# A change to a kernel

A Trainium2 kernel in Tile for eight cores. Each change is traced through the code before it is run; then its result is given, and at the end why.

## The inputs

From the reference program:

~~~python
kernel_name = 'mk_xattn_ffn_d1_seqx_r4_aff8f9'
~~~

The reference program's inputs, by name, type and shape, before any split over the cores:

~~~text
x: bfloat16 [4, 512, 512]
ctx_1024: bfloat16 [4, 512, 256]
fside_BxSx2_0: bfloat16 [4, 512, 2]
L0_xattn_Wq: bfloat16 [512, 512]
L0_xattn_Wkv: bfloat16 [256, 1024]
L0_xattn_Wout: bfloat16 [512, 512]
L0_xattn_bout: bfloat16 [512]
L0_ffn_w_fc: bfloat16 [2048, 512]
L0_ffn_w_proj: bfloat16 [512, 2048]
~~~

## The kernel

This version passes the check below. Lines that stand in the diff are not repeated here, as marked.

~~~python
# ... lines 1 to 19 stand in the diff
    return {
        "x": (ab, "hbm", None),
        "ctx_1024": (ab, None, None),
        "fside_BxSx2_0": (ab, None, None),
        "L0_ffn_w_fc": (allc, None),
        "L0_ffn_w_proj": (None, allc),
    }
def kernel(tc, ins, outs):
    nc = tc.nc
    x_d = ins["x"]
    ctx_d = ins["ctx_1024"]
    pos_d = ins["fside_BxSx2_0"]
    wq_d, wkv_d = ins["L0_xattn_Wq"], ins["L0_xattn_Wkv"]
# ... lines 33 to 103 stand in the diff
                                op0=ALU.mult, op1=ALU.add)
        nc.vector.tensor_scalar(out=rnd[:], in0=rnd[:], scalar1=MAGIC, scalar2=TWO_PI,
                                op0=ALU.subtract, op1=ALU.mult)
# ... lines 107 to 204 stand in the diff
                                 rhs=wkv[:, k, 512:1024], start=(k == 0), stop=(k == 1))
# ... lines 206 to 225 stand in the diff
            nc.tensor.matmul(pg[:], lhsT=ones_f[:], rhs=tot[:], start=True, stop=True)
            nc.vector.tensor_scalar(out=gam[:], in0=pg[:], scalar1=1.0 / NW, scalar2=None, op0=ALU.mult)
            nc.vector.tensor_scalar(out=thr[:, 0:2], in0=gam[:], scalar1=EPS_IN, scalar2=0.5,
# ... lines 229 to 360 stand in the diff
            var = P2.tile([128, 2], F32, name="var")
# ... lines 362 to 414 stand in the diff
~~~

## The check

Each version is built for the chip and then run in the instruction-level simulator with its race detector on. The run must end, and the outputs must be finite and agree with the reference within bounds. A version can fail by a data race, a semaphore race, a deadlock, NaN or inf, wrong values, a read of memory that it has not written, or a refusal by the build. The simulator fills memory that was never written with NaN and refuses most reads of bytes that still belong to an earlier tile. Tile gives a tile its slot at its first write; tiles of one tag take their slots in the order in which the code first writes them, while other ready work may be reordered; a deadlock over slots is found when the kernel is built.

## Change 1, to the kernel above

~~~diff
--- before.py
+++ after.py
@@ -1,19 +1,24 @@
 import math
+from contextlib import ExitStack
 import concourse.bass as bass
-import concourse.tile as tile
 from concourse import mybir
 from concourse.masks import make_identity
 F32 = mybir.dt.float32
+I32 = mybir.dt.int32
 BF16 = mybir.dt.bfloat16
 ACT = mybir.ActivationFunctionType
 ALU = mybir.AluOpType
 AX = mybir.AxisListType
+ENG = mybir.EngineType
 GROUPS = [list(range(8))]
 EPS_OUT = 1e-5
 EPS_IN = 1e-6
 MAGIC = 12582912.0
 TWO_PI = 2.0 * math.pi
 NW = 2048 * 512
+RS_MAGIC = 1593771998.0
+RS_C1 = -1.621488275112609
+RS_C2 = -1.8898831439885622
 def input_shard_spec():
     ab = ("core_a", "core_b")
     allc = ("core_a", "core_b", "hbm")
@@ -33,71 +38,109 @@
     wo_d, bo_d = ins["L0_xattn_Wout"], ins["L0_xattn_bout"]
     wf_d, wp_d = ins["L0_ffn_w_fc"], ins["L0_ffn_w_proj"]
     out_d = outs[0]
-    from contextlib import ExitStack
     with ExitStack() as st:
         P1 = st.enter_context(tc.sbuf_pool(name="const", bufs=1))
         P2 = st.enter_context(tc.sbuf_pool(name="work", bufs=2))
-        P3 = st.enter_context(tc.sbuf_pool(name="pp", bufs=3))
+        P4 = st.enter_context(tc.sbuf_pool(name="pp", bufs=4))
         PS = st.enter_context(tc.psum_pool(name="ps_s", bufs=2))
-        PM = st.enter_context(tc.psum_pool(name="ps_m", bufs=3))
+        PM = st.enter_context(tc.psum_pool(name="ps_m", bufs=2))
         PA = st.enter_context(tc.psum_pool(name="ps_av", bufs=1))
+        x = P1.tile([128, 2, 512], BF16, name="x")
+        nc.sync.dma_start(out=x[:], in_=x_d[0, :, :].rearrange("(t p) d -> p t d", p=128))
+        wkv = P1.tile([128, 2, 1024], BF16, name="wkv")
+        wkv_v = wkv_d[:, :].rearrange("(k p) d -> p k d", p=128)
+        nc.scalar.dma_start(out=wkv[:, :, 0:512], in_=wkv_v[:, :, 0:512])
         ctx = P1.tile([128, 4, 256], BF16, name="ctx")
         nc.sync.dma_start(out=ctx[:], in_=ctx_d[0, :, :].rearrange("(t p) d -> p t d", p=128))
-        wkv = P1.tile([128, 2, 1024], BF16, name="wkv")
-        nc.scalar.dma_start(out=wkv[:], in_=wkv_d[:, :].rearrange("(k p) d -> p k d", p=128))
+        wq = P1.tile([128, 4, 512], BF16, name="wq")
+        nc.scalar.dma_start(out=wq[:], in_=wq_d[:, :].rearrange("(k p) d -> p k d", p=128))
         pos = P1.tile([128, 6, 2], BF16, name="pos")
         nc.sync.dma_start(out=pos[:, 0:4, :], in_=pos_d[0, :, :].rearrange("(t p) a -> p t a", p=128))
-        pid = nc.sync.partition_id()
+        pid = nc.gpsimd.partition_id()
         half_id = pid % 2
-        nc.sync.dma_start(
+        nc.gpsimd.dma_start(
             out=pos[:, 4:6, :],
             in_=pos_d[0, bass.ds(half_id * 256, 256), :].rearrange("(t p) a -> p t a", p=128),
         )
-        x = P1.tile([128, 2, 512], BF16, name="x")
-        nc.sync.dma_start(out=x[:], in_=x_d[0, :, :].rearrange("(t p) d -> p t d", p=128))
-        wq = P1.tile([128, 4, 512], BF16, name="wq")
-        nc.scalar.dma_start(out=wq[:], in_=wq_d[:, :].rearrange("(k p) d -> p k d", p=128))
         wf = P1.tile([128, 2, 512], BF16, name="wf")
         nc.sync.dma_start(out=wf[:], in_=wf_d[:, :].rearrange("(t p) d -> p t d", p=128))
         wp = P1.tile([128, 4, 256], BF16, name="wp")
         nc.sync.dma_start(out=wp[:], in_=wp_d[:, :].rearrange("(t p) d -> p t d", p=128))
+        nc.scalar.dma_start(out=wkv[:, :, 512:1024], in_=wkv_v[:, :, 512:1024])
         wo = P1.tile([128, 4, 512], BF16, name="wo")
         nc.sync.dma_start(out=wo[:], in_=wo_d[:, :].rearrange("(k p) d -> p k d", p=128))
         bo = P1.tile([128, 512], BF16, name="bo")
-        nc.sync.dma_start(out=bo[:], in_=bo_d[:].partition_broadcast(128))
+        nc.gpsimd.memset(bo[:], 0.0)
+        nc.sync.dma_start(out=bo[0:1, :], in_=bo_d[:].unsqueeze(0))
         ident = P1.tile([128, 128], BF16, name="ident")
         make_identity(nc, ident[:])
-        hmask = P1.tile([128, 8], F32, name="hmask")
+        freq = P1.tile([128, 2, 4], F32, name="freq")
+        for i in range(4):
+            nc.gpsimd.memset(freq[:, :, i:i + 1], 10000.0 ** (-i / 4.0))
+        eps1 = P1.tile([128, 1], F32, name="eps1")
+        nc.gpsimd.memset(eps1[:], EPS_OUT)
+        hmask = P1.tile([128, 4], F32, name="hmask")
         nc.gpsimd.memset(hmask[:], 0.0)
         for base in (0, 64):
-            m1 = P2.tile([128, 8], F32, name="hm")
+            m1 = P2.tile([128, 4], F32, name="hm")
             nc.gpsimd.memset(m1[:], 1.0)
             nc.gpsimd.affine_select(out=m1[:], in_=m1[:], compare_op=ALU.is_ge, fill=0.0,
-                                    base=-base, pattern=[[-8, 8]], channel_multiplier=1)
+                                    base=-base, pattern=[[-16, 4]], channel_multiplier=1)
             nc.gpsimd.affine_select(out=m1[:], in_=m1[:], compare_op=ALU.is_ge, fill=0.0,
-                                    base=base + 7, pattern=[[8, 8]], channel_multiplier=-1)
+                                    base=base + 15, pattern=[[16, 4]], channel_multiplier=-1)
             nc.gpsimd.tensor_tensor(out=hmask[:], in0=hmask[:], in1=m1[:], op=ALU.add)
         ones_f = P1.tile([128, 128], F32, name="ones_f")
         nc.gpsimd.memset(ones_f[:], 1.0)
         ones_b = P1.tile([128, 128], BF16, name="ones_b")
         nc.gpsimd.memset(ones_b[:], 1.0)
-        eps1 = P1.tile([128, 1], F32, name="eps1")
-        nc.gpsimd.memset(eps1[:], EPS_OUT)
-        eps2 = P1.tile([128, 1], F32, name="eps2")
-        nc.gpsimd.memset(eps2[:], EPS_IN * EPS_OUT)
-        eps3 = P1.tile([128, 1], F32, name="eps3")
-        nc.gpsimd.memset(eps3[:], EPS_IN)
-        freq = P1.tile([128, 2, 4], F32, name="freq")
-        for i in range(4):
-            nc.gpsimd.memset(freq[:, :, i:i + 1], 10000.0 ** (-i / 4.0))
         v1 = P1.tile([128, 4, 32, 17], BF16, name="v1")
         nc.gpsimd.memset(v1[:, :, :, 16:17], 1.0)
+        st.enter_context(tc.manual_schedule(engines={ENG.PE, ENG.Activation, ENG.DVE}))
+        xT = P1.tile([128, 4, 256], BF16, name="xT")
+        ctxT = P1.tile([128, 2, 512], BF16, name="ctxT")
+        kT = P1.tile([128, 4, 512], BF16, name="kT")
+        qbd = [P1.tile([128, 4, 4, 128], BF16, name=f"qbd{t}") for t in range(2)]
+        rstd1 = P1.tile([128, 2], F32, name="rstd1")
+        tab = P1.tile([128, 6, 2, 2, 8], BF16, name="tab")
+        def rsqrt(v, n):
+            i1 = P2.tile([128, n], I32, name="rs_i")
+            nc.vector.tensor_scalar(out=i1[:], in0=v.bitcast(I32), scalar1=1, scalar2=None,
+                                    op0=ALU.logical_shift_right)
+            z = P2.tile([128, n], I32, name="rs_z")
+            nc.vector.tensor_scalar(out=z[:], in0=i1[:], scalar1=-1.0, scalar2=RS_MAGIC,
+                                    op0=ALU.mult, op1=ALU.add)
+            zf = z[:].bitcast(F32)
+            for i, cst in enumerate((RS_C1, RS_C2)):
+                t = P2.tile([128, n], F32, name=f"rs_t{i}")
+                nc.vector.scalar_tensor_tensor(out=t[:], in0=zf, scalar=v, in1=zf, op0=ALU.mult, op1=ALU.mult)
+                zn = P2.tile([128, n], F32, name=f"rs_n{i}")
+                nc.vector.scalar_tensor_tensor(out=zn[:], in0=t[:], scalar=cst, in1=zf, op0=ALU.add, op1=ALU.mult)
+                zf = zn[:]
+            return zn
+        mv = P1.tile([128, 2, 2], F32, name="mv")
+        xc = P1.tile([128, 2, 512], BF16, name="xc")
+        for t in range(2):
+            s6 = P2.tile([128, 6], F32, name="s6")
+            nc.vector.bn_stats(out=s6[:], in_=x[:, t, :])
+            nc.vector.bn_aggr(out=mv[:, t, :], in_=s6[:])
+            nc.vector.tensor_scalar(out=xc[:, t, :], in0=x[:, t, :], scalar1=mv[:, t, 0:1], scalar2=None,
+                                    op0=ALU.subtract)
+        ptc = PM.tile([128, 2, 512], BF16, name="m")
+        for k in range(2):
+            for t in range(4):
+                nc.tensor.transpose(ptc[:, k, t * 128:(t + 1) * 128], ctx[:, t, k * 128:(k + 1) * 128], ident[:])
+        nc.scalar.activation(out=ctxT[:], in_=ptc[:], func=ACT.Copy)
+        ptx = PM.tile([128, 4, 256], BF16, name="m")
+        for t in range(2):
+            for k in range(4):
+                nc.tensor.transpose(ptx[:, k, t * 128:(t + 1) * 128], xc[:, t, k * 128:(k + 1) * 128], ident[:])
+            nc.vector.tensor_copy(out=xT[:, :, t * 128:(t + 1) * 128], in_=ptx[:, :, t * 128:(t + 1) * 128])
         ang = P1.tile([128, 6, 2, 8], F32, name="ang")
         nc.vector.tensor_tensor(
-            out=ang[:, :, 0, :].rearrange("p t (a i) -> p t a i", a=2),
+            out=ang[:, :, 1, :].rearrange("p t (a i) -> p t a i", a=2),
             in0=pos[:].unsqueeze(3).broadcast_to([128, 6, 2, 4]),
             in1=freq[:].unsqueeze(1).broadcast_to([128, 6, 2, 4]), op=ALU.mult)
-        nc.vector.tensor_scalar(out=ang[:, :, 1, :], in0=ang[:, :, 0, :], scalar1=math.pi / 2,
+        nc.vector.tensor_scalar(out=ang[:, :, 0, :], in0=ang[:, :, 1, :], scalar1=math.pi / 2,
                                 scalar2=None, op0=ALU.add)
         rnd = P1.tile([128, 6, 2, 8], F32, name="rnd")
         nc.vector.tensor_scalar(out=rnd[:], in0=ang[:], scalar1=1.0 / TWO_PI, scalar2=MAGIC,
@@ -107,98 +150,50 @@
         nc.vector.tensor_tensor(out=ang[:], in0=ang[:], in1=rnd[:], op=ALU.subtract)
         nc.vector.tensor_scalar(out=ang[:], in0=ang[:], scalar1=3.1415925, scalar2=-3.1415925,
                                 op0=ALU.min, op1=ALU.max)
-        trig = P1.tile([128, 6, 2, 8], BF16, name="trig")
-        nc.scalar.activation(out=trig[:], in_=ang[:], func=ACT.Sin)
-        tex8 = P1.tile([128, 6, 2, 2, 8, 8], BF16, name="tex8")
-        tb = trig[:].unsqueeze(3).broadcast_to([128, 6, 2, 8, 8])
-        for f in range(2):
+        nc.scalar.activation(out=tab[:, :, 0, :, :], in_=ang[:, :, 0, :].unsqueeze(2).broadcast_to([128, 6, 2, 8]),
+                             func=ACT.Sin)
+        nc.scalar.activation(out=tab[:, :, 1, 0, :], in_=ang[:, :, 1, :], func=ACT.Sin)
+        nc.scalar.activation(out=tab[:, :, 1, 1, :], in_=ang[:, :, 1, :], func=ACT.Sin, scale=-1.0)
+        nc.scalar.preload_act_table_set("natural_log_exp_and_others")
+        lv = P2.tile([128, 2], F32, name="lv")
+        nc.scalar.activation(out=lv[:], in_=mv[:, :, 1], func=ACT.Ln, bias=eps1[:])
+        nc.scalar.activation(out=rstd1[:], in_=lv[:], func=ACT.Exp, scale=-0.5)
+        def perm(w, k):
+            return w[:, k, 0:512].rearrange("p (h j u) -> p h u j", j=8, u=2)
+        def proj_k(dst, kt):
+            for k in range(2):
+                nc.tensor.matmul(dst, lhsT=ctxT[:, k, kt * 128:(kt + 1) * 128], rhs=perm(wkv, k),
+                                 start=(k == 0), stop=(k == 1))
+        def proj_q(dst, t):
+            for k in range(4):
+                nc.tensor.matmul(dst, lhsT=xT[:, k, t * 128:(t + 1) * 128], rhs=perm(wq, k),
+                                 start=(k == 0), stop=(k == 3))
+        def rope(src, t):
+            tt = P2.tile([128, 32, 2, 16], BF16, name="rope_t")
+            nc.vector.tensor_tensor(
+                out=tt[:], in0=src[:].rearrange("p (h d) -> p h d", d=16).unsqueeze(2).broadcast_to([128, 32, 2, 16]),
+                in1=tab[:, t, :, :, :].rearrange("p f u j -> p f (u j)").unsqueeze(1).broadcast_to([128, 32, 2, 16]),
+                op=ALU.mult)
+            r = P2.tile([128, 32, 2, 8], BF16, name="rope_r")
             for u in range(2):
-                dst, src = tex8[:, :, f, u, :, :], tb[:, :, f, :, :]
-                if f == 0 and u == 0:
-                    nc.vector.tensor_scalar(out=dst, in0=src, scalar1=-1.0, scalar2=None, op0=ALU.mult)
-                else:
-                    nc.vector.tensor_copy(out=dst, in_=src)
-        tabk = P1.tile([128, 2, 512], BF16, name="tabk")
-        tabq = P1.tile([128, 2, 256], BF16, name="tabq")
-        pt = PM.tile([128, 2, 512], BF16, name="m")
-        for f in range(2):
-            for t in range(4):
-                nc.tensor.transpose(pt[:, f, t * 128:(t + 1) * 128],
-                                    tex8[:, t, f, :, :, :].rearrange("p u h d -> p (u h d)"), ident[:])
-        nc.vector.tensor_copy(out=tabk[:], in_=pt[:])
-        pt = PM.tile([128, 2, 256], BF16, name="m")
-        for f in range(2):
-            for t in range(2):
-                nc.tensor.transpose(pt[:, f, t * 128:(t + 1) * 128],
-                                    tex8[:, 4 + t, f, :, :, :].rearrange("p u h d -> p (u h d)"), ident[:])
-        nc.vector.tensor_copy(out=tabq[:], in_=pt[:])
-        ctxT = P1.tile([128, 2, 512], BF16, name="ctxT")
-        pt = PM.tile([128, 2, 512], BF16, name="m")
-        for k in range(2):
-            for t in range(4):
-                nc.tensor.transpose(pt[:, k, t * 128:(t + 1) * 128],
-                                    ctx[:, t, k * 128:(k + 1) * 128], ident[:])
-        nc.vector.tensor_copy(out=ctxT[:], in_=pt[:])
-        def ln_stats(src, name, extra_scale, eps_t):
-            st_ = P2.tile([128, 6], F32, name=name + "_st")
-            nc.vector.bn_stats(out=st_[:], in_=src)
-            mv = P2.tile([128, 2], F32, name=name + "_mv")
-            nc.vector.bn_aggr(out=mv[:], in_=st_[:])
-            lv = P2.tile([128, 1], F32, name=name + "_lv")
-            nc.scalar.activation(out=lv[:], in_=mv[:, 1:2], func=ACT.Ln, scale=extra_scale, bias=eps_t[:])
-            rs = P2.tile([128, 1], F32, name=name + "_rs")
-            nc.scalar.activation(out=rs[:], in_=lv[:], func=ACT.Exp, scale=-0.5)
-            return mv, rs
-        xn = P1.tile([128, 2, 512], BF16, name="xn")
-        for t in range(2):
-            mv, rs = ln_stats(x[:, t, :], "ln1", 1.0, eps1)
-            nc.vector.tensor_scalar(out=xn[:, t, :], in0=x[:, t, :], scalar1=mv[:, 0:1],
-                                    scalar2=rs[:], op0=ALU.subtract, op1=ALU.mult)
-        xnT = P1.tile([128, 4, 256], BF16, name="xnT")
-        pt = PM.tile([128, 4, 256], BF16, name="m")
-        for k in range(4):
-            for t in range(2):
-                nc.tensor.transpose(pt[:, k, t * 128:(t + 1) * 128],
-                                    xn[:, t, k * 128:(k + 1) * 128], ident[:])
-        nc.vector.tensor_copy(out=xnT[:], in_=pt[:])
-        xb = P1.tile([128, 2, 512], F32, name="xb")
-        nc.gpsimd.tensor_tensor(out=xb[:], in0=x[:], in1=bo[:].unsqueeze(1).broadcast_to([128, 2, 512]),
-                                op=ALU.add)
-        def proj_pairs(dst, dst_sw, w, c, nk, rhs):
-            for k in range(nk):
-                wv = w[:, k, c * 128:(c + 1) * 128].rearrange("p (n u) -> p n u", u=2)
-                for d, flip in ((dst, 0), (dst_sw, 1)):
-                    for u in range(2):
-                        nc.tensor.matmul(d[u * 64:(u + 1) * 64, :], lhsT=wv[:, :, u ^ flip], rhs=rhs[:, k, :],
-                                         start=(k == 0), stop=(k == nk - 1), skip_group_check=True)
-        kT = [None] * 4
-        qbd = [None] * 4
-        def make_k(c):
-            pk = PM.tile([128, 512], F32, name="m")
-            pw = PM.tile([128, 512], F32, name="m")
-            proj_pairs(pk, pw, wkv, c, 2, ctxT)
-            t1 = P2.tile([128, 512], BF16, name="kt1")
-            nc.vector.tensor_tensor(out=t1[:], in0=pk[:], in1=tabk[:, 1, :], op=ALU.mult)
-            t2 = P2.tile([128, 512], BF16, name="kt2")
-            nc.vector.tensor_tensor(out=t2[:], in0=pw[:], in1=tabk[:, 0, :], op=ALU.mult)
-            kT[c] = P1.tile([128, 512], BF16, name=f"kT{c}")
-            nc.vector.tensor_tensor(out=kT[c][:], in0=t1[:], in1=t2[:], op=ALU.add)
-        def make_q(c):
-            pq = PM.tile([128, 256], F32, name="m")
-            pw = PM.tile([128, 256], F32, name="m")
-            proj_pairs(pq, pw, wq, c, 4, xnT)
-            t1 = P2.tile([128, 256], BF16, name="qt1")
-            nc.vector.tensor_tensor(out=t1[:], in0=pq[:], in1=tabq[:, 1, :], op=ALU.mult)
-            t2 = P2.tile([128, 256], BF16, name="qt2")
-            nc.vector.tensor_tensor(out=t2[:], in0=pw[:], in1=tabq[:, 0, :], op=ALU.mult)
-            qr = P2.tile([128, 256], BF16, name="qr")
-            nc.vector.tensor_tensor(out=qr[:], in0=t1[:], in1=t2[:], op=ALU.add)
-            qbd[c] = P1.tile([128, 2, 8, 128], BF16, name=f"qbd{c}")
-            for e in range(8):
-                nc.vector.tensor_scalar(out=qbd[c][:, :, e, :],
-                                        in0=qr[:].rearrange("p (a q) -> p a q", a=2),
-                                        scalar1=hmask[:, e:e + 1], scalar2=None, op0=ALU.mult)
-        def make_v(kt):
+                nc.vector.tensor_tensor(out=r[:, :, u, :], in0=tt[:, :, 0, 8 * u:8 * u + 8],
+                                        in1=tt[:, :, 1, 8 - 8 * u:16 - 8 * u], op=ALU.add)
+            return r
+        def transp4(r):
+            pt = PM.tile([128, 4, 128], BF16, name="m")
+            for c in range(4):
+                nc.tensor.transpose(pt[:, c, :], r[:, 8 * c:8 * c + 8, :, :].rearrange("p h u j -> p (h u j)"),
+                                    ident[:])
+            return pt
+        def q_masks(t, pt):
+            qt = P2.tile([128, 4, 128], BF16, name="qt")
+            nc.vector.tensor_copy(out=qt[:], in_=pt[:])
+            for e in range(4):
+                nc.vector.tensor_scalar(out=qbd[t][:, :, e, :], in0=qt[:], scalar1=hmask[:, e:e + 1], scalar2=None,
+                                        op0=ALU.mult)
+        def k_evac(kt, pt):
+            nc.vector.tensor_copy(out=kT[:, :, kt * 128:(kt + 1) * 128], in_=pt[:])
+        def v_make(kt):
             pv = PM.tile([128, 512], F32, name="m")
             for k in range(2):
                 nc.tensor.matmul(pv[:], lhsT=ctxT[:, k, kt * 128:(kt + 1) * 128],
@@ -206,20 +201,22 @@
             nc.vector.tensor_copy(out=v1[:, kt, :, 0:16], in_=pv[:].rearrange("p (h d) -> p h d", d=16))
         part = P1.tile([128, 2], F32, name="part")
         allpart = P1.tile([128, 8, 2], F32, name="allpart")
-        gath = P1.tile([128, 8, 2052], BF16, name="gath")
-        send = P1.tile([128, 2052], BF16, name="send")
+        sendf = P1.tile([128, 1024], BF16, name="sendf")
+        sendp = P1.tile([128, 1028], BF16, name="sendp")
+        gf = P1.tile([128, 8, 1024], BF16, name="gf")
+        gp = P1.tile([128, 8, 1028], BF16, name="gp")
+        gam = P1.tile([128, 2], F32, name="gam")
+        thr = P1.tile([128, 4], F32, name="thr")
+        tern = [None, None]
         def weights_a():
-            nc.vector.tensor_reduce(out=part[:, 0:1], in_=wf[:].rearrange("p t d -> p (t d)"), axis=AX.X,
-                                    op=ALU.add, apply_absolute_value=True)
-            nc.vector.tensor_reduce(out=part[:, 1:2], in_=wp[:].rearrange("p t d -> p (t d)"), axis=AX.X,
-                                    op=ALU.add, apply_absolute_value=True)
+            for i, w in enumerate((wf, wp)):
+                nc.vector.tensor_reduce(out=part[:, i:i + 1], in_=w[:].rearrange("p t d -> p (t d)"), axis=AX.X,
+                                        op=ALU.add, apply_absolute_value=True)
             with tc.collective(replica_groups=GROUPS, shared_outs=[allpart[:]], sems=1) as cc:
                 inc = cc.remote_dma_broadcast_einops(allpart[:], part[:], remote_sem=cc.sems[0],
                                                      repeat="R p f -> S p R f")
                 cc.wait_inc(cc.sems[0], inc, acquire=[allpart[:]])
-        gam = P1.tile([128, 2], F32, name="gam")
-        thr = P1.tile([128, 4], F32, name="thr")
-        def weights_b():
+        def weights_g():
             tot = P2.tile([128, 2], F32, name="tot")
             nc.vector.tensor_reduce(out=tot[:], in_=allpart[:].rearrange("p r f -> p f r"), axis=AX.X, op=ALU.add)
             pg = PM.tile([128, 2], F32, name="m")
@@ -229,132 +226,175 @@
                                     op0=ALU.add, op1=ALU.mult)
             nc.vector.tensor_scalar(out=thr[:, 2:4], in0=gam[:], scalar1=EPS_IN, scalar2=-0.5,
                                     op0=ALU.add, op1=ALU.mult)
-            tern = []
-            for i, w in enumerate((wf, wp)):
-                wv = w[:].rearrange("p t d -> p (t d)")
-                lo = P2.tile([128, 1024], BF16, name="tlo")
-                nc.vector.tensor_scalar(out=lo[:], in0=wv, scalar1=thr[:, 2 + i:3 + i], scalar2=None, op0=ALU.is_lt)
-                t = P1.tile([128, 1024], BF16, name=f"tern{i}")
-                nc.vector.scalar_tensor_tensor(out=t[:], in0=wv, scalar=thr[:, i:i + 1], in1=lo[:],
-                                               op0=ALU.is_gt, op1=ALU.subtract)
-                tern.append(t)
-            rsum = P2.tile([128, 4], F32, name="rsum")
-            nc.vector.tensor_reduce(out=rsum[:], in_=tern[1][:].rearrange("p (t d) -> p t d", t=4), axis=AX.X,
-                                    op=ALU.add)
-            nc.vector.tensor_copy(out=send[:, 2048:2052], in_=rsum[:])
+        def weights_t(i):
+            w = (wf, wp)[i]
+            wv = w[:].rearrange("p t d -> p (t d)")
+            lo = P2.tile([128, 1024], BF16, name="tlo")
+            nc.vector.tensor_scalar(out=lo[:], in0=wv, scalar1=thr[:, 2 + i:3 + i], scalar2=None, op0=ALU.is_lt)
+            hi = P2.tile([128, 1024], BF16, name="thi")
+            nc.vector.tensor_scalar(out=hi[:], in0=wv, scalar1=thr[:, i:i + 1], scalar2=None, op0=ALU.is_gt)
+            tern[i] = P1.tile([128, 1024], BF16, name=f"tern{i}")
+            nc.vector.tensor_tensor(out=tern[i][:], in0=hi[:], in1=lo[:], op=ALU.subtract)
+        def weights_f():
             pt = PM.tile([128, 4, 256], BF16, name="m")
             for k in range(4):
                 for t in range(2):
                     nc.tensor.transpose(pt[:, k, t * 128:(t + 1) * 128],
                                         tern[0][:, t * 512 + k * 128: t * 512 + (k + 1) * 128], ident[:])
-            nc.vector.tensor_copy(out=send[:, 0:1024], in_=pt[:].rearrange("p k h -> p (k h)"))
+            nc.vector.tensor_copy(out=sendf[:], in_=pt[:].rearrange("p k h -> p (k h)"))
+            with tc.collective(replica_groups=GROUPS, shared_outs=[gf[:]], sems=1) as cc:
+                inc = cc.remote_dma_broadcast_einops(gf[:], sendf[:], remote_sem=cc.sems[0],
+                                                     repeat="R p f -> S p R f")
+                cc.wait_inc(cc.sems[0], inc, acquire=[gf[:]])
+        def weights_p():
             pt = PM.tile([128, 2, 512], BF16, name="m")
             for mm in range(2):
                 for t in range(4):
                     nc.tensor.transpose(pt[:, mm, t * 128:(t + 1) * 128],
                                         tern[1][:, t * 256 + mm * 128: t * 256 + (mm + 1) * 128], ident[:])
-            nc.vector.tensor_copy(out=send[:, 1024:2048], in_=pt[:].rearrange("p k h -> p (k h)"))
-            with tc.collective(replica_groups=GROUPS, shared_outs=[gath[:]], sems=1) as cc:
-                inc = cc.remote_dma_broadcast_einops(gath[:], send[:], remote_sem=cc.sems[0],
+            nc.vector.tensor_copy(out=sendp[:, 0:1024], in_=pt[:].rearrange("p k h -> p (k h)"))
+            pr = PM.tile([128, 4], F32, name="m")
+            for t in range(4):
+                for mm in range(2):
+                    nc.tensor.matmul(pr[:, t:t + 1], lhsT=sendp[:, mm * 512 + t * 128:mm * 512 + (t + 1) * 128],
+                                     rhs=ones_b[:, 0:1], start=(mm == 0 and t == 0), stop=(mm == 1 and t == 3),
+                                     skip_group_check=True)
+            nc.vector.tensor_copy(out=sendp[:, 1024:1028], in_=pr[:])
+            with tc.collective(replica_groups=GROUPS, shared_outs=[gp[:]], sems=1) as cc:
+                inc = cc.remote_dma_broadcast_einops(gp[:], sendp[:], remote_sem=cc.sems[0],
                                                      repeat="R p f -> S p R f")
-                cc.wait_inc(cc.sems[0], inc, acquire=[gath[:]])
+                cc.wait_inc(cc.sems[0], inc, acquire=[gp[:]])
         tsumb = P1.tile([128, 512], F32, name="tsumb")
         def weights_c():
             ts4 = P2.tile([128, 4], F32, name="ts4")
-            nc.vector.tensor_reduce(out=ts4[:], in_=gath[:, :, 2048:2052].rearrange("p r f -> p f r"), axis=AX.X,
+            nc.vector.tensor_reduce(out=ts4[:], in_=gp[:, :, 1024:1028].rearrange("p r f -> p f r"), axis=AX.X,
                                     op=ALU.add)
-            dg = P2.tile([128, 4, 128], BF16, name="dg")
+            dg = P2.tile([128, 4, 128], F32, name="dg")
             for j in range(4):
                 nc.vector.tensor_scalar(out=dg[:, j, :], in0=ident[:], scalar1=ts4[:, j:j + 1], scalar2=None,
                                         op0=ALU.mult)
             pm = PM.tile([128, 512], F32, name="m")
-            nc.tensor.matmul(pm[:], lhsT=ones_b[:], rhs=dg[:].rearrange("p j d -> p (j d)"), start=True, stop=True)
+            nc.tensor.matmul(pm[:], lhsT=ones_f[:], rhs=dg[:].rearrange("p j d -> p (j d)"), start=True, stop=True)
             nc.vector.tensor_copy(out=tsumb[:], in_=pm[:])
-        attn = {}
-        def attend(hf, c):
-            if c == 0:
-                attn[hf] = P2.tile([128, 512], BF16, name="attn")
-            av = PA.tile([128, 8, 17], F32, name="av")
-            for kt in range(4):
-                s = PS.tile([128, 1024], F32, name="s")
-                for b in range(2):
-                    nc.tensor.matmul(s[:, b * 512:(b + 1) * 512], lhsT=kT[c][:, kt * 128:(kt + 1) * 128],
-                                     rhs=qbd[c][:, hf, 4 * b:4 * b + 4, :].rearrange("p e q -> p (e q)"),
-                                     start=True, stop=True)
-                p = P3.tile([128, 8, 128], BF16, name="p")
-                nc.scalar.activation(out=p[:].rearrange("p e q -> p (e q)"), in_=s[:], func=ACT.Exp, scale=0.25)
-                for e in range(8):
-                    nc.tensor.matmul(av[:, e, :], lhsT=p[:, e, :], rhs=v1[:, kt, 8 * c + e, :],
-                                     start=(kt == 0 and e == 0), stop=(kt == 3 and e == 7),
-                                     skip_group_check=True)
-            rc = P2.tile([128, 8], F32, name="rc")
-            nc.vector.reciprocal(out=rc[:], in_=av[:, :, 16])
-            nc.vector.tensor_tensor(out=attn[hf][:, c * 128:(c + 1) * 128].rearrange("p (e d) -> p e d", d=16),
-                                    in0=av[:, :, 0:16], in1=rc[:].unsqueeze(2).broadcast_to([128, 8, 16]),
-                                    op=ALU.mult)
-        x1 = [None, None]
-        xnT2 = [None, None]
-        fcs = [None, None]
-        ht = [None, None]
-        def post_attn(hf):
+        units = [(hf, cp, kt, c) for hf in range(2) for cp in range(2) for kt in range(4)
+                 for c in (2 * cp, 2 * cp + 1)]
+        sbuf = {}
+        pbuf = {}
+        attn = [P1.tile([128, 512], BF16, name=f"attn{h}") for h in range(2)]
+        av = [None, None]
+        dens = {}
+        def emit_s(u):
+            hf, cp, kt, c = units[u]
+            s = PS.tile([128, 1024], F32, name="s")
+            for b in range(2):
+                nc.tensor.matmul(s[:, b * 512:(b + 1) * 512],
+                                 lhsT=kT[64 * b:64 * b + 64, c, kt * 128:(kt + 1) * 128],
+                                 rhs=qbd[hf][64 * b:64 * b + 64, c, :, :].rearrange("p e q -> p (e q)"),
+                                 start=True, stop=True)
+            sbuf[u] = s
+        def emit_exp(u):
+            p = P4.tile([128, 8, 128], BF16, name="p")
+            nc.scalar.activation(out=p[:].rearrange("p e q -> p (e q)"), in_=sbuf.pop(u)[:], func=ACT.Exp, scale=0.25)
+            pbuf[u] = p
+        def emit_av(u):
+            hf, cp, kt, c = units[u]
+            first, last = u % 8 == 0, u % 8 == 7
+            if first:
+                for g in range(2):
+                    av[g] = PA.tile([128, 16, 17], F32, name=f"av{g}")
+            p = pbuf.pop(u)
+            for e in range(8):
+                for g in range(2):
+                    nc.tensor.matmul(av[g][:, (c % 2) * 8 + e, :], lhsT=p[64 * g:64 * g + 64, e, :],
+                                     rhs=v1[64 * g:64 * g + 64, kt, 8 * c + e, :],
+                                     start=(first and e == 0), stop=(last and e == 7), skip_group_check=True)
+            if last:
+                n0 = P2.tile([128, 16, 17], F32, name="n0")
+                nc.vector.tensor_copy(out=n0[:], in_=av[0][:])
+                n1 = P1.tile([128, 16, 17], F32, name=f"n1_{u}")
+                nc.vector.tensor_tensor(out=n1[:], in0=av[1][:], in1=n0[:], op=ALU.add)
+                dens[u] = n1
+                rc = P2.tile([128, 16], F32, name="rc")
+                nc.vector.reciprocal(out=rc[:], in_=n1[:, :, 16])
+                nc.vector.tensor_tensor(
+                    out=attn[hf][:, cp * 256:(cp + 1) * 256].rearrange("p (e d) -> p e d", d=16),
+                    in0=n1[:, :, 0:16], in1=rc[:].unsqueeze(2).broadcast_to([128, 16, 16]), op=ALU.mult)
+        x1 = [P1.tile([128, 512], F32, name=f"x1_{h}") for h in range(2)]
+        aT = [None, None]
+        po = [None, None]
+        yb = [None, None]
+        xnT2 = [P1.tile([128, 4, 128], BF16, name=f"xnT2_{h}") for h in range(2)]
+        ht = [P1.tile([128, 16, 128], BF16, name=f"ht{h}") for h in range(2)]
+        h2 = [P1.tile([128, 16, 128], BF16, name=f"h2{h}") for h in range(2)]
+        fcs = P1.tile([128, 16, 128], BF16, name="fcs")
+        o_own = [P1.tile([128, 512], BF16, name=f"o_own{h}") for h in range(2)]
+        def pa_t(hf):
             pt = PM.tile([128, 4, 128], BF16, name="m")
             for k in range(4):
                 nc.tensor.transpose(pt[:, k, :], attn[hf][:, k * 128:(k + 1) * 128], ident[:])
-            aT = P2.tile([128, 4, 128], BF16, name="aT")
-            nc.vector.tensor_copy(out=aT[:], in_=pt[:])
-            po = PM.tile([128, 512], F32, name="m")
-            for k in range(4):
-                nc.tensor.matmul(po[:], lhsT=aT[:, k, :], rhs=wo[:, k, :], start=(k == 0), stop=(k == 3))
-            x1[hf] = P1.tile([128, 512], F32, name=f"x1_{hf}")
-            nc.vector.tensor_tensor(out=x1[hf][:], in0=po[:], in1=xb[:, hf, :], op=ALU.add)
-            mv, rs = ln_stats(x1[hf][:], "ln2", 1.0 + EPS_IN, eps2)
-            y = P2.tile([128, 512], BF16, name="y")
-            nc.vector.tensor_scalar(out=y[:], in0=x1[hf][:], scalar1=mv[:, 0:1], scalar2=rs[:],
+            aT[hf] = P2.tile([128, 4, 128], BF16, name="aT")
+            nc.vector.tensor_copy(out=aT[hf][:], in_=pt[:])
+        def pa_pre(hf):
+            po[hf] = PM.tile([128, 512], F32, name="m")
+            nc.tensor.matmul(po[hf][:], lhsT=ident[:], rhs=x[:, hf, :], start=True, stop=False)
+            nc.tensor.matmul(po[hf][:], lhsT=ones_b[:], rhs=bo[:], start=False, stop=False)
+        def pa_wout(hf, ks):
+            for k in ks:
+                nc.tensor.matmul(po[hf][:], lhsT=aT[hf][:, k, :], rhs=wo[:, k, :], start=False, stop=(k == 3))
+        def pa_ln(hf, act_copy):
+            if act_copy:
+                nc.scalar.activation(out=x1[hf][:], in_=po[hf][:], func=ACT.Copy)
+            s6 = P2.tile([128, 6], F32, name="s6")
+            nc.vector.bn_stats(out=s6[:], in_=po[hf][:])
+            m2 = P2.tile([128, 2], F32, name="m2")
+            nc.vector.bn_aggr(out=m2[:], in_=s6[:])
+            if not act_copy:
+                nc.vector.tensor_copy(out=x1[hf][:], in_=po[hf][:])
+            vv = P2.tile([128, 1], F32, name="vv")
+            nc.vector.tensor_scalar(out=vv[:], in0=m2[:, 1:2], scalar1=1.0 + EPS_IN, scalar2=EPS_OUT * EPS_IN,
+                                    op0=ALU.mult, op1=ALU.add)
+            rs = rsqrt(vv[:], 1)
+            yb[hf] = P2.tile([128, 512], BF16, name="y")
+            nc.vector.tensor_scalar(out=yb[hf][:], in0=x1[hf][:], scalar1=m2[:, 0:1], scalar2=rs[:],
                                     op0=ALU.subtract, op1=ALU.mult)
+        def pa_t2(hf):
             pt = PM.tile([128, 4, 128], BF16, name="m")
             for k in range(4):
-                nc.tensor.transpose(pt[:, k, :], y[:, k * 128:(k + 1) * 128], ident[:])
-            xnT2[hf] = P1.tile([128, 4, 128], BF16, name=f"xnT2_{hf}")
+                nc.tensor.transpose(pt[:, k, :], yb[hf][:, k * 128:(k + 1) * 128], ident[:])
             nc.vector.tensor_copy(out=xnT2[hf][:], in_=pt[:])
-        def fc_group(hf, g):
+        def fc_mm(dst, hf, m):
+            r, mm = m // 2, m % 2
+            for k in range(4):
+                nc.tensor.matmul(dst, lhsT=gf[:, r, k * 256 + mm * 128:k * 256 + (mm + 1) * 128],
+                                 rhs=xnT2[hf][:, k, :], start=(k == 0), stop=(k == 3))
+        def fc_spill(g):
             pf = PM.tile([128, 4, 128], F32, name="m")
             for mi in range(4):
-                m = 4 * g + mi
-                r, mm = m // 2, m % 2
-                for k in range(4):
-                    nc.tensor.matmul(pf[:, mi, :], lhsT=gath[:, r, k * 256 + mm * 128:k * 256 + (mm + 1) * 128],
-                                     rhs=xnT2[hf][:, k, :], start=(k == 0), stop=(k == 3))
-            return pf
-        def fc(hf, spill):
-            ht[hf] = P1.tile([128, 16, 128], BF16, name=f"ht{hf}")
-            if spill:
-                fcs[hf] = P1.tile([128, 16, 128], BF16, name=f"fcs{hf}")
-            for g in range(4):
-                pf = fc_group(hf, g)
-                if spill:
-                    nc.vector.tensor_copy(out=fcs[hf][:, 4 * g:4 * g + 4, :], in_=pf[:])
-                else:
-                    nc.scalar.activation(out=ht[hf][:, 4 * g:4 * g + 4, :], in_=pf[:], func=ACT.Gelu,
-                                         scale=gam[:, 0:1])
-        def gelu_spilled(hf):
-            for g in range(2):
-                nc.scalar.activation(out=ht[hf][:, 8 * g:8 * g + 8, :], in_=fcs[hf][:, 8 * g:8 * g + 8, :],
-                                     func=ACT.Gelu, scale=gam[:, 0:1])
-        o_own = P1.tile([128, 2, 512], BF16, name="o_own")
+                fc_mm(pf[:, mi, :], 0, 4 * g + mi)
+            nc.vector.tensor_copy(out=fcs[:, 4 * g:4 * g + 4, :], in_=pf[:])
+        def gelu_spilled(g):
+            nc.scalar.activation(out=ht[0][:, 8 * g:8 * g + 8, :], in_=fcs[:, 8 * g:8 * g + 8, :],
+                                 func=ACT.Gelu, scale=gam[:, 0:1])
+            nc.gpsimd.tensor_tensor(out=h2[0][:, 8 * g:8 * g + 8, :], in0=ht[0][:, 8 * g:8 * g + 8, :],
+                                    in1=ht[0][:, 8 * g:8 * g + 8, :], op=ALU.mult)
+        def fc_gelu(hf, g):
+            pf = PS.tile([128, 8, 128], F32, name="s")
+            for mi in range(8):
+                fc_mm(pf[:, mi, :], hf, 8 * g + mi)
+            nc.scalar.activation(out=ht[hf][:, 8 * g:8 * g + 8, :], in_=pf[:], func=ACT.Gelu, scale=gam[:, 0:1])
+            nc.vector.tensor_tensor(out=h2[hf][:, 8 * g:8 * g + 8, :], in0=ht[hf][:, 8 * g:8 * g + 8, :],
+                                    in1=ht[hf][:, 8 * g:8 * g + 8, :], op=ALU.mult)
         def proj(hf):
-            h2 = P2.tile([128, 16, 128], BF16, name="h2")
-            nc.vector.tensor_tensor(out=h2[:], in0=ht[hf][:], in1=ht[hf][:], op=ALU.mult)
             acc = PM.tile([128, 512], F32, name="m")
             sm = PM.tile([128, 2], F32, name="m")
             for m in range(16):
                 r, mm = m // 2, m % 2
-                nc.tensor.matmul(acc[:], lhsT=ht[hf][:, m, :],
-                                 rhs=gath[:, r, 1024 + mm * 512:1024 + (mm + 1) * 512],
-                                 start=(m == 0), stop=(m == 15))
                 nc.tensor.matmul(sm[:, 0:1], lhsT=ht[hf][:, m, :], rhs=ones_b[:, 0:1],
                                  start=(m == 0), stop=False, skip_group_check=True)
+                nc.tensor.matmul(acc[:], lhsT=ht[hf][:, m, :], rhs=gp[:, r, mm * 512:(mm + 1) * 512],
+                                 start=(m == 0), stop=(m == 15))
             for m in range(16):
-                nc.tensor.matmul(sm[:, 1:2], lhsT=h2[:, m, :], rhs=ones_b[:, 0:1],
+                nc.tensor.matmul(sm[:, 1:2], lhsT=h2[hf][:, m, :], rhs=ones_b[:, 0:1],
                                  start=False, stop=(m == 15), skip_group_check=True)
             nm = P2.tile([128, 2], F32, name="nm")
             nc.vector.tensor_scalar(out=nm[:], in0=sm[:], scalar1=1.0 / 2048, scalar2=None, op0=ALU.mult)
@@ -362,53 +402,123 @@
             nc.vector.tensor_scalar(out=var[:, 0:1], in0=nm[:, 0:1], scalar1=-1.0, scalar2=None, op0=ALU.mult)
             nc.vector.scalar_tensor_tensor(out=var[:, 1:2], in0=nm[:, 0:1], scalar=var[:, 0:1], in1=nm[:, 1:2],
                                            op0=ALU.mult, op1=ALU.add)
-            lv = P2.tile([128, 1], F32, name="lv3")
-            nc.scalar.activation(out=lv[:], in_=var[:, 1:2], func=ACT.Ln, bias=eps3[:])
-            rs = P2.tile([128, 1], F32, name="rs3")
-            nc.scalar.activation(out=rs[:], in_=lv[:], func=ACT.Exp, scale=-0.5)
+            vv = P2.tile([128, 1], F32, name="vv3")
+            nc.vector.tensor_scalar(out=vv[:], in0=var[:, 1:2], scalar1=0.0, scalar2=EPS_IN, op0=ALU.max, op1=ALU.add)
+            rs = rsqrt(vv[:], 1)
             rg = P2.tile([128, 1], F32, name="rg")
             nc.vector.tensor_tensor(out=rg[:], in0=rs[:], in1=gam[:, 1:2], op=ALU.mult)
             u = P2.tile([128, 512], F32, name="u")
             nc.vector.scalar_tensor_tensor(out=u[:], in0=tsumb[:], scalar=var[:, 0:1], in1=acc[:],
                                            op0=ALU.mult, op1=ALU.add)
-            nc.vector.scalar_tensor_tensor(out=o_own[:, hf, :], in0=u[:], scalar=rg[:], in1=x1[hf][:],
+            nc.vector.scalar_tensor_tensor(out=o_own[hf][:], in0=u[:], scalar=rg[:], in1=x1[hf][:],
                                            op0=ALU.mult, op1=ALU.add)
-        weights_a()
-        make_k(0)
-        make_q(0)
-        make_v(0)
-        make_v(1)
-        make_v(2)
-        make_v(3)
-        attend(0, 0)
-        make_k(1)
-        make_q(1)
-        weights_b()
-        attend(0, 1)
-        make_k(2)
-        make_q(2)
-        attend(0, 2)
-        make_k(3)
-        make_q(3)
-        attend(0, 3)
-        weights_c()
-        attend(1, 0)
-        post_attn(0)
-        attend(1, 1)
-        fc(0, True)
-        attend(1, 2)
-        attend(1, 3)
+        every = [P1.tile([128, 8, 512], BF16, name=f"every{h}") for h in range(2)]
+        od = out_d[:, :, :].rearrange("b (s h p) d -> h p (b s) d", s=2, h=2, p=128)
+        def ship(hf):
+            with tc.collective(replica_groups=GROUPS, shared_outs=[every[hf][:]], sems=1) as cc:
+                inc = cc.remote_dma_broadcast_einops(every[hf][:], o_own[hf][:],
+                                                     remote_sem=cc.sems[0], repeat="R p f -> S p R f")
+                cc.wait_inc(cc.sems[0], inc, acquire=[every[hf][:]])
+            for i, eng in enumerate((nc.sync, nc.scalar)):
+                eng.dma_start(out=od[hf, :, 4 * i:4 * i + 4, :], in_=every[hf][:, 4 * i:4 * i + 4, :])
+        sp = [PS.tile([128, 1024], F32, name="s") for _ in range(2)]
+        sb = {}
+        def evac(name, src, scale=None):
+            sb[name] = P1.tile([128, 512], BF16, name="e_" + name)
+            if scale is None:
+                nc.scalar.activation(out=sb[name][:], in_=src, func=ACT.Copy)
+            else:
+                nc.scalar.activation(out=sb[name][:], in_=src, func=ACT.Copy, scale=scale)
+        proj_k(sp[0][:, 0:512], 0)
+        evac("k0", sp[0][:, 0:512])
+        proj_q(sp[0][:, 512:1024], 0)
+        evac("q0", sp[0][:, 512:1024], rstd1[:, 0:1])
+        rk = rope(sb["k0"], 0)
+        rq = rope(sb["q0"], 4)
+        proj_k(sp[1][:, 0:512], 1)
+        evac("k1", sp[1][:, 0:512])
+        proj_k(sp[1][:, 512:1024], 2)
+        evac("k2", sp[1][:, 512:1024])
+        pt = transp4(rk)
+        k_evac(0, pt)
+        pt = transp4(rq)
+        q_masks(0, pt)
+        emit_s(0)
+        emit_s(1)
+        rk = rope(sb["k1"], 1)
+        v_make(0)
+        def fill(u):
+            nonlocal rk, rq
+            if u == 0:
+                pt = transp4(rk)
+                k_evac(1, pt)
+            elif u == 1:
+                pk = PM.tile([128, 512], F32, name="m")
+                proj_k(pk[:], 3)
+                sb["k3"] = P1.tile([128, 512], BF16, name="e_k3")
+                nc.vector.tensor_copy(out=sb["k3"][:], in_=pk[:])
+                rk = rope(sb["k2"], 2)
+                pt = transp4(rk)
+                k_evac(2, pt)
+            elif u == 2:
+                v_make(1)
+            elif u == 3:
+                rk = rope(sb["k3"], 3)
+                pt = transp4(rk)
+                k_evac(3, pt)
+            elif u == 4:
+                v_make(2)
+                weights_a()
+            elif u == 6:
+                v_make(3)
+            elif u == 8:
+                pq = PM.tile([128, 512], F32, name="m")
+                proj_q(pq[:], 1)
+                sb["q1"] = P1.tile([128, 512], BF16, name="e_q1")
+                nc.vector.tensor_scalar(out=sb["q1"][:], in0=pq[:], scalar1=rstd1[:, 1:2], scalar2=None, op0=ALU.mult)
+                weights_g()
+                weights_t(0)
+            elif u == 9:
+                weights_f()
+                weights_t(1)
+            elif u == 10:
+                weights_p()
+                rq = rope(sb["q1"], 5)
+            elif u == 12:
+                pt = transp4(rq)
+                q_masks(1, pt)
+            elif u == 16:
+                pa_pre(0)
+            elif u == 18:
+                pa_t(0)
+                pa_wout(0, (0, 1))
+            elif u == 19:
+                pa_wout(0, (2, 3))
+                pa_ln(0, False)
+            elif u == 23:
+                pa_t2(0)
+            elif u in (25, 27, 29):
+                fc_spill((u - 25) // 2)
+            elif u == 30:
+                weights_c()
+        for u in range(32):
+            emit_exp(u)
+            if u + 2 < 32:
+                emit_s(u + 2)
+            emit_av(u)
+            fill(u)
+        nc.scalar.preload_act_table_set("gelu_and_others")
+        fc_spill(3)
+        pa_t(1)
+        pa_pre(1)
         gelu_spilled(0)
-        post_attn(1)
+        gelu_spilled(1)
+        pa_wout(1, range(4))
+        pa_ln(1, True)
         proj(0)
-        fc(1, False)
+        pa_t2(1)
+        ship(0)
+        fc_gelu(1, 0)
+        fc_gelu(1, 1)
         proj(1)
-        every = P1.tile([128, 8, 1024], BF16, name="every")
-        with tc.collective(replica_groups=GROUPS, shared_outs=[every[:]], sems=1) as cc:
-            inc = cc.remote_dma_broadcast_einops(every[:], o_own[:].rearrange("p h d -> p (h d)"),
-                                                 remote_sem=cc.sems[0], repeat="R p f -> S p R f")
-            cc.wait_inc(cc.sems[0], inc, acquire=[every[:]])
-        od = out_d[:, :, :].rearrange("b (s h p) d -> p (b s) h d", s=2, h=2, p=128)
-        ev = every[:].rearrange("p r (h d) -> p r h d", h=2)
-        for i, eng in enumerate((nc.sync, nc.scalar)):
-            eng.dma_start(out=od[:, 4 * i:4 * i + 4, :, :], in_=ev[:, 4 * i:4 * i + 4, :, :])
+        ship(1)
~~~

### Trace

1. Diff in order.
   - Imports and constants: `I32`, `ENG`, and the `RS_*` seeds for an inverse square root on VectorE.
   - Pools: `pp` goes to 4 buffers and `ps_m` to 2. `ps_av` now holds tags `av0` and `av1`.
   - Loads: reordered. `wkv` arrives in two halves and `bo` as one row over a memset.
   - `hmask` becomes [128,4]. Scheduling becomes manual for PE, Activation and DVE.
   - RoPE now works on token rows with `tab`, followed by `transp4`, `k_evac` and `q_masks` into `kT` and `qbd`.
   - Weights: `gath` splits into `gf` and `gp`, so there is one more gather.
   - Attention: 32 units through `emit_s`, `emit_exp` and `emit_av`, with other work in `fill(u)`.
   - Output projection accumulates x and bias in PSUM. FFN and `proj` are rearranged, and `ship` runs twice.

2. PSUM space. `ps_s` is 2 × 4096 B, 4 banks. `ps_m` is 2 banks. `av0` and `av1` are 16·17·4 = 1088 B each, one bank each. The sum is 8, exactly the PSUM of a partition.

3. Do the two row halves collide in PSUM? `emit_s` with b=0 and b=1 uses rows 0–63 and 64–127 but writes columns `b * 512`, which are separate 2 KiB banks. `emit_av` writes `av[g]`, one tile per row half. The Trainium skill's PSUM page forbids different row tiles from accessing one bank at the same time; `av[g] = PA.tile([128, 16, 17], F32, name=f"av{g}")` keeps them apart.

4. Accumulation in `av[g]`. At u=0, e=0, `start` clears the bank's bits. Unit 1 writes columns 8–15, whose bits are clear, so it overwrites. Units 2–7 add. `stop` falls at u=7, e=7. The same page's rule of one `first_mm` per bank gives the intended sums.

5. Masks. For base 0 the two selects keep 16e ≤ p ≤ 16e+15; for base 64 they keep 64+16e ≤ p ≤ 79+16e. Rows of `kT` are (h u j), 16 per head, so half b with e gives head 4b+e, matching `p[:, e, :]` and `8 * c + e` in `v1`.

6. RoPE signs. `tab` holds cos at f=0, and sin and −sin at f=1. `r[u=0]` = x0·cos + x1·(−sin); `r[u=1]` = x1·cos + x0·sin. The rotation agrees with the removed tables.

7. `rsqrt`. The first step negates and the second negates back. The seed is about 0.735/√v, then 0.735·(1.6215−0.540) ≈ 0.795, then 0.795·(1.8899−0.631) ≈ 1.000. Positive and accurate.

8. Does each unit find its `kT` columns written? `units` runs kt outside c, so u=0,1 are kt 0; u=2,3 are kt 1; u=4,5 are kt 2; u=6,7 are kt 3. The loop body is `emit_exp(u)`, then `emit_s(u + 2)`, then `emit_av(u)`, then `fill(u)`.
   - Before the loop, the only write into `kT` is `k_evac(0, pt)`, columns 0–127. `rk = rope(sb["k1"], 1)` makes the rotated rows but neither transposes nor copies them.
   - Trip u=0: `emit_s(2)` has kt=1, c=0 and reads `kT[64 * b:64 * b + 64, c, kt * 128:(kt + 1) * 128]`, columns 128–255. `k_evac(1, pt)` stands in `fill(0)`, later in the same trip.
   - Dependencies are recorded in code order, so this later write becomes a write after the read, not a producer. PE is also held to its written order, and the transposes that feed `k_evac(1, pt)` come after `emit_s(2)` on that queue.
   - So columns 128–255 of `kT`, a bufs=1 const tile with its own tag, have no writer before the matmul of unit 2.

9. Could anything else write those bytes? No memset touches `kT`, and the other `k_evac` calls are in `fill(1)` and `fill(3)`. The slot exists from `k_evac(0, pt)`, so the tile itself is live but that region is fresh. `emit_s(3)`, at u=1, follows `fill(0)` and is covered. `emit_s(4)` at u=2 follows `fill(1)`, and `emit_s(6)` at u=4 follows `fill(3)`.

10. The same question for `v1`. `v_make(0)` precedes the loop. At u=2, `emit_av(2)` reads `v1[..., 1, ...]`, while `v_make(1)` is in `fill(2)`, after it. Only column 16 was set, by the memset, so columns 0–15 are unwritten. `emit_av(4)` before `v_make(2)` and `emit_av(6)` before `v_make(3)` repeat it. These come after the read in step 8.

11. The second query half: `q_masks(1, pt)` is in `fill(12)`, and `emit_s(16)` is issued at u=14. That read has its writer.

12. Slots of `s`: `sp[0]` and `sp[1]` are drained by the four `evac` calls before `emit_s(0)` and `emit_s(1)` need them, and `emit_s(u + 2)` follows `emit_exp(u)`. Slots of `m`: `po[0]` holds one from u=16 to u=19, and `pa_t(0)` uses the other. In `proj(0)` both are wanted, after `pa_ln(1, True)` drains `po[1]`. No cycle appears.

13. SBUF. Const tiles come to about 144 KiB, `work` about 31 KiB, `pp` 8 KiB, near 183 KiB against the roughly 208 KiB the Trainium skill's SBUF page gives. There is room.

14. Weighing. The reads of steps 8 and 10 happen on every schedule, because code order fixes them. The earliest is unit 2's score matmul on `kT` columns 128–255, whose bytes hold the fill pattern. NaN in scores and outputs would be the consequence, but the cause met first is the unwritten read. The forecast is a failure by a read of memory never written.

Verdict before the run: it reads memory that it has not written, or goes out of bounds (chance of passing: 4 in 100).

### Result

The version read memory that it had not written, or went out of bounds.

~~~text
concourse.bass_interp.WorkerFailure: Worker process crashed during simulation: 1 (exit code 1), 2 (exit code 1), 3 (exit code 1), 4 (exit code 1), 5 (exit code 1), 6 (exit code 1), 7 (exit code 1), 8 (exit code 1)
Worker 1 raised RuntimeError: Attempt to read data for sbuf tensor kT_169 (id: 26) accessed memory that's uninitialized
(The other workers' errors are in this exception's `raised`, and on stderr.)
~~~

## Trying a fix

Steps 8 and 10 found this: tensor `kT_169` is `kT`, whose columns 128–255 unit 2 reads too early, and `v1` hides the same slip at units 2, 4 and 6. Running `fill(u)` ahead of `emit_s(u + 2)` and `emit_av(u)` supplies all four writers in one place.

~~~diff
--- before.py
+++ after.py
@@ -504,8 +504,8 @@
         for u in range(32):
             emit_exp(u)
+            fill(u)
             if u + 2 < 32:
                 emit_s(u + 2)
             emit_av(u)
-            fill(u)
         nc.scalar.preload_act_table_set("gelu_and_others")
         fc_spill(3)
~~~

`k_evac` 1, 2 and 3 now precede `emit_s` of units 2, 4 and 6, and `v_make` 1, 2 and 3 precede `emit_av` of the same units. Nothing in `fill(u)` needs `emit_av(u)`: `pa_t(0)` at 18 needs only unit 15. The order within each PSUM tag stays, and no space is added. The risk left is a hidden fault later on, in the collectives or the new arithmetic, which never ran. A pass is likely. Chance of passing: 83 in 100.

The patched version passed the check.

The pass confirms that every `kT` and `v1` region is written before it is read, on this schedule and within the check; the patched version was not run on a chip. The patch cures the fault. It gives up some freedom: in each trip with side work and an `emit_s(u + 2)`, that work now precedes `emit_s(u + 2)` in PE's order, though only trip 0 needs that; in trips 2, 4 and 6 the side work need only precede `emit_av(u)`. "Which never ran" overstates: PE order puts unit 0's scores, hence `rope(sb["k0"], 0)`, before the failing read.

## Why change 1 failed

The deciding rule: a tile region that a matmul reads must be written, in code order, before it is read, and to Tile a writer that comes later in code order counts as an overwrite. Before the change, `make_k(c)` wrote all of `kT[c]` and the four `make_v` calls stood ahead of the first `attend`, so no read could outrun its writer.

A chip would be harmed too (not run): the matmul would take whatever SBUF holds there as keys, and the softmax would carry that into the output.

The trace in hindsight. The forecast was right, by the right cause. Step 8 decided it, and step 9 ruled out any other writer.

The result agrees with step 14 on which fault is met first. The `v1` reads of step 10 come later and did not show in the message. The patched version has none of them: each `v_make` of trips 2, 4 and 6 now stands before the `emit_av` of its trip. Its pass is consistent with steps 11 to 13, which found no slot cycle or space shortage; the pools and tiles they count were kept.

To carry over. When side work in a loop writes slices that the loop's matmuls read, whether for the same unit or for one ahead, list for each unit the trip that writes its operand slice and the trip that reads it, and compare code order within the trip, doing `kT` and `v1` separately.
